# A change to a kernel

A Trainium2 kernel in raw Bass. Each change is traced through the code before it is run; then its result is given, and at the end why.

## The inputs

From the reference program:

~~~python
kernel_name = 'mk_flamingo_gated_d1_seqx_r4_d0d2cd'
~~~

The reference program's inputs, by name, type and shape:

~~~text
x: float32 [4, 512, 512]
ctx_512: float32 [4, 512, 128]
g_xattn: float32 [1]
g_ffn: float32 [1]
L0_xattn_W: float32 [1, 256]
L0_xattn_b: float32 [1]
L0_ffn_gate_w: float32 [16, 512]
L0_ffn_gate_up_packed: int32 [16, 64, 768]
L0_ffn_gate_up_scales: float32 [16, 4, 768]
L0_ffn_down_packed: int32 [16, 48, 512]
L0_ffn_down_scales: float32 [16, 3, 512]
L0_ffn_shared_gate_up_packed: int32 [64, 768]
L0_ffn_shared_gate_up_scales: float32 [4, 768]
L0_ffn_shared_down_packed: int32 [48, 512]
L0_ffn_shared_down_scales: float32 [3, 512]
~~~

## The kernel

This version passes the check below. Parts that the changes do not touch are left out, as marked.

~~~python
import math
from contextlib import ExitStack
import concourse.bass as bass
from concourse import mybir
F32, F16 = mybir.dt.float32, mybir.dt.float16
I32, U16 = mybir.dt.int32, mybir.dt.uint16
ALU = mybir.AluOpType
ACT = mybir.ActivationFunctionType
AX = mybir.AxisListType.X
P = 128
LN_EPS = 1e-5
P_ASEM = 0.6
# ... lines 13 to 15 left out
X_SCALE = 2.0 ** 4
W_SCALE = 2.0 ** 8
# ... lines 18 to 20 left out
def gated_xattn_moe(nc, x, ctx_512, g_xattn, g_ffn, xattn_w, xattn_b, gate_w, gu_packed, gu_scales,
                    dn_packed, dn_scales, sh_gu_packed, sh_gu_scales, sh_dn_packed, sh_dn_scales, out):
    B, S, H = x.shape
    D = ctx_512.shape[2]
    E = gu_packed.shape[0]
    GU = gu_packed.shape[2]
    I = GU // 2
    NT = B * S // P
    TB = S // P
    HC = H // P
    IC = I // P
    GR = H // NIB
    G_GU = gu_scales.shape[1]
    RG = P // NIB
    NE = E + 1
    T = B * S
    ROW = H + E
    KMAX = T // P
    SLOTS = T * TOP_K // P + E
    DUMP = T
    assert B == 4
    assert T <= 2048
    assert D == P and H // G_GU == P and I // dn_scales.shape[1] == P and 2 * GR == P
    x_t = x.rearrange("b (i p) h -> b p i h", p=P)
    out_t = out[0:T].rearrange("(b i p) h -> b p i h", b=B, p=P)
    ctx_t = ctx_512.rearrange("b (i p) d -> b p i d", p=P)
# ... lines 47 to 52 stand in the diff
        def psum(name, shape, dt):
            return ctx.enter_context(nc.psum_tensor(name, shape, dt))
        def sem(name):
            return ctx.enter_context(nc.semaphore(name))
        X = sb("X", [P, NT, H], F32)
        xT = sb("xT", [P, NT, 2, HC, P], F16)
        wgu = sb("wgu", [P, 2, 2, HC, GU], F16)
        wdn = sb("wdn", [P, 2, 2, IC, H], F16)
        gu_raw = sb("gu_raw", [P, 2, GU], I32)
        dn_raw = sb("dn_raw", [P, 2, IC, H], I32)
        gu_sc = sb("gu_sc", [P, 2, 2, GU], F16)
        dn_sc = sb("dn_sc", [P, 2, 2, IC, H], F16)
# ... lines 65 to 68 left out
        dn_bits = sb("dn_bits", [P, H], I32)
        dn_code = sb("dn_code", [P, H], F16)
        dn_shift = sb("dn_shift", [P, 1], I32)
# ... lines 72 to 74 left out
        aT = sb("aT", [P, 2, 2, IC, P], F16)
# ... lines 76 to 99 left out
        mix_room = sb("mix_room", [P, 3, 2, H], F32)
        spare, xmix, xn = (mix_room[:, k] for k in range(3))
        sig = xT[:, :].rearrange("p i a c t -> p i (a c t)").bitcast(F32)
# ... lines 103 to 122 left out
        SC_SH, SD_SH = G_GU * GU // P, IC * H // P
        sc_cut = [0, SC_SH, SC_SH * NE, SC_SH * NE + SD_SH, (SC_SH + SD_SH) * NE]
        SCW = sc_cut[-1]
        sc_room = wgu[:, 1].rearrange("p a c n -> p (a c n)")
        sc_all = sc_room[:, 0:2 * SCW].bitcast(F32)
# ... lines 128 to 133 stand in the diff
        place = spare.rearrange("p b h -> p (b h)").bitcast(F16).rearrange("p (q i) -> p q i", i=NT)
        xg = room_b[:, 0:2 * ROW].rearrange("p (b n) -> p b n", b=2)
        at = [2 * ROW]
        def in_room_b(shape, dt):
            n = math.prod(shape[1:])
            piece = room_b[:, at[0]:at[0] + n]
            at[0] += n
            assert at[0] <= B * S
# ... lines 142 to 144 left out
        tok = in_room_b([P, SLOTS], I32)
# ... lines 146 to 152 left out
        pos_i = sb("pos_i", [P, 3, TOP_K, NT], I32)
# ... lines 154 to 163 left out
        tiles_i = sb("tiles_i", [P, E], I32)
        tiles_f = sb("tiles_f", [P, E], F32)
        cum_f = sb("cum_f", [P, E], F32)
        odd_i = sb("odd_i", [P, 1], I32)
# ... lines 168 to 170 left out
        first_tiles_i = sb("first_tiles_i", [P, E], I32)
        pairs_i = sb("pairs_i", [P, 1], I32)
# ... lines 173 to 175 left out
        slot_i = sb("slot_i", [P, SLOTS], I32)
        others_i = sb("others_i", [P, SLOTS], I32)
        iota_s = sb("iota_s", [P, SLOTS], F32)
        idx_g = sb("idx_g", [P, 2], I32)
        idx_s = sb("idx_s", [P, 2], I32)
        wslot = sb("wslot", [P, 2, E], F32)
# ... lines 182 to 188 stand in the diff
        sj_ps = bank[0:4]
        tp_ps = bank[4:6]
        lg_ps = bank[6]
        si_ps = (bank[7], bank[6])
        rt_ps = bank[7]
        xT_ps = bank[7].bitcast(F16)
# ... lines 195 to 197 left out
        ld_sc = sem("ld_sc")
        st_sc_sh = sem("st_sc_sh")
        st_sc = sem("st_sc")
        ld_w = [sem("ld_w0"), sem("ld_w1")]
# ... lines 202 to 234 left out
        at_done = sem("at_done")
        aT_done = sem("aT_done")
        y_done = sem("y_done")
        acc_done = sem("acc_done")
# ... lines 239 to 244 stand in the diff
        sel_ready = sem("sel_ready")
        count_ready = sem("count_ready")
        onehot_ready = sem("onehot_ready")
        values_ready = sem("values_ready")
# ... lines 249 to 258 left out
        yev_done = sem("yev_done")
        added = [sem("added0"), sem("added1")]
        idx_g_ready = sem("idx_g_ready")
        idx_s_ready = sem("idx_s_ready")
        block = ctx.enter_context(nc.Block())
        def chunk_h(ap, c):
            return ap.rearrange("p (q c) -> p c q", c=HC)[:, c, :]
# ... lines 266 to 271 stand in the diff
                    .then_inc(ld_w[buf], 16)
            for t in range(IC):
                sp.dma_start(dn_raw[:, buf, t, :],
                             dp[t * RG:(t + 1) * RG].unsqueeze(1).broadcast_to([RG, NIB, H])).then_inc(ld_w[buf], 16)
        def load_scales(sp, buf, n):
            for hl in range(2):
# ... lines 278 to 293 stand in the diff
                return slice(sc_cut[k], sc_cut[k + 1])
# ... lines 295 to 302 stand in the diff
                sp.dma_start(X[:, b * TB:(b + 1) * TB, :], x_t[b]).then_inc(ld_x[b], 16)
            load_ctx(0)
            load_x(0)
            for b in range(1, B):
                load_ctx(b)
            load_x(1)
            sp.wait_ge(vs, SPLIT_STEPS)
# ... lines 310 to 317 stand in the diff
            load_scales(sp, 0, 0)
            sp.wait_ge(ld_w[0], 16 * LOADS)
# ... lines 320 to 326 stand in the diff
                sp.wait_ge(xl_ready, i + 1)
                sp.dma_start(rows_dram[i * P:(i + 1) * P, 0:H],
                             xhl[:, i % ROWS_AHEAD].rearrange("p a h -> p (a h)").bitcast(F32))\
                    .then_inc(st_rows[i % ROWS_AHEAD], 16)
            sp.wait_ge(pool_const, POOL_CONST)
            sp.dma_start(rows_dram[T:T + P, :].rearrange("p (a n) -> p a n", a=4),
                         zeros[:, :].unsqueeze(1).broadcast_to([P, 4, ROW // 4])).then_inc(rows_zero, 16)
            sp.dma_start(out[T:T + P, :].rearrange("p (a n) -> p a n", a=4),
                         zeros[:, 0:H // 4].unsqueeze(1).broadcast_to([P, 4, H // 4])).then_inc(st_out, 16)
            sp.wait_ge(cw_ready, 1)
            sp.dma_start(rows_dram[0:T, H:ROW].rearrange("(i p) e -> p i e", p=P), cw[:, :, :])\
                .then_inc(st_cw, 16)
            sp.wait_ge(dq_ready, 1)
            load_expert(sp, gu_packed[1], dn_packed[1], 0, 2)
# ... lines 341 to 355 stand in the diff
            nc.gpsimd.memset(ones[:, :], 1.0).then_inc(pool_const, 1)
            nc.gpsimd.memset(id32[:, :], 0.0).then_inc(pool_const, 1)
            nc.gpsimd.memset(id16[:, :], 0.0).then_inc(pool_const, 1)
            nc.gpsimd.memset(mhalf[:, :], -0.5).then_inc(pool_const, 1)
# ... lines 360 to 363 left out
            for dst, pattern, base, mult in ((token1[:, :], [[P, NT]], 1, 1), (dump_row[:, :], [[0, 1]], DUMP + 1, 1),
                                             (iota_s[:, :], [[1, SLOTS]], 0, 0),
                                             (before_s[:, :], [[16, SLOTS // 2], [16, 2]], 0, 0)):
                nc.gpsimd.iota(dst, pattern, base=base, channel_multiplier=mult,
# ... lines 368 to 376 left out
            def inverse_std(k, b):
                pool.wait_ge(ve_ready[k], b + 1)
                cols = slice(b * TB, (b + 1) * TB)
                nc.gpsimd.tensor_tensor(rstd[:, k, cols], veps[:, k, cols], mhalf[:, cols], ALU.pow).then_inc(rstd_ready[k], 1)
            def scaled_x(b):
                pool.wait_ge(ln_ready, b + 1)
                for i in range(b * TB, (b + 1) * TB):
                    nc.gpsimd.tensor_scalar(X[:, i, :], X[:, i, :], lnA[:, i:i + 1], lnB[:, i:i + 1],
                                            ALU.mult, ALU.add).then_inc(xmix_ready, 1)
            def norm_factors(b):
                pool.wait_ge(rstd_ready[1], b + 1)
                at = slice(b * TB, (b + 1) * TB)
                nc.gpsimd.tensor_scalar(xs2[:, at], rstd[:, 1, at], X_SCALE, None, ALU.mult).then_inc(xs2_ready, 1)
                nc.gpsimd.tensor_scalar(xm2[:, at], rstd[:, 1, at], -X_SCALE, None, ALU.mult).then_inc(xs2_ready, 1)
                pool.wait_ge(xs2_ready, 3 * b + 2)
                nc.gpsimd.tensor_tensor(xm2[:, at], xm2[:, at], mv2[:, at, 0], ALU.mult).then_inc(xs2_ready, 1)
# ... lines 393 to 429 left out
            def gather(s, b):
# ... lines 431 to 434 left out
                nc.gpsimd.tensor_copy(idx_g[:, b:b + 1], tok[:, bass.ds(s, 1)]).then_inc(idx_g_ready, 1)
                pool.wait_ge(idx_g_ready, s + 1)
                hold_wait()
                nc.gpsimd.indirect_dma_start(xg[:, b, :], None, rows_dram[:, :],
                                             bass.IndirectOffsetOnAxis(idx_g[:, b:b + 1], 0)).then_inc(xg_ld[b], 16)
            def add(s, b):
                pool.wait_ge(st_out, 16 * (B + 1))
                if not isinstance(s, int) or s >= 2:
                    pool.wait_ge(added[b], 8 * (s - b))
                nc.gpsimd.tensor_copy(idx_s[:, b:b + 1], tok[:, bass.ds(s, 1)]).then_inc(idx_s_ready, 1)
                pool.wait_ge(idx_s_ready, s + 1)
                if isinstance(s, int):
                    if s >= 1:
                        pool.wait_ge(added[1 - b], 8 * (s + b))
                else:
                    others = pool.value_load(others_i[0:1, bass.ds(s, 1)], min_val=16, max_val=8 * SLOTS)
                    pool.wait_ge(added[1 - b], others)
                pool.wait_ge(yev_done, s + 1)
                hold_wait()
                nc.gpsimd.indirect_dma_start(out[:, :], bass.IndirectOffsetOnAxis(idx_s[:, b:b + 1], 0), y_sb[:, b, :],
                                             None, compute_op=ALU.add).then_inc(added[b], 16)
# ... lines 456 to 458 left out
            inner = pool.value_load(pairs_i[0:1, 0:1], min_val=E // 2 - 2, max_val=SLOTS // 2 - 2)
# ... lines 460 to 468 left out
            for b in range(2):
                pool.wait_ge(added[b], 16 * inner + 32)
        @block.scalar
        def _(a):
# ... lines 473 to 475 left out
            a.dma_start(bias[:, :], xattn_b.unsqueeze(0).broadcast_to([P, 1])).then_inc(ld_const, 16)
            a.dma_start(gates[:, 0:1], g_xattn.unsqueeze(0).broadcast_to([P, 1])).then_inc(ld_const, 16)
            a.dma_start(gates[:, 1:2], g_ffn.unsqueeze(0).broadcast_to([P, 1])).then_inc(ld_const, 16)
# ... lines 479 to 481 left out
            def copy_ctxT(b):
                a.wait_ge(ctxT_ps_ready, b + 1)
                nc.scalar.activation(ctxT[:, b, :], tp_ps[b % 2][:, :], ACT.Copy).then_inc(ctxT_ready, 1)
# ... lines 485 to 490 left out
            def high_x(i):
# ... lines 492 to 495 left out
                nc.scalar.activation(xhl[:, i % ROWS_AHEAD, 0, :], X[:, i, :], ACT.Identity, scale=xs2[:, i:i + 1],
# ... lines 497 to 499 left out
                nc.scalar.activation(xn[:, i % 2, :], X[:, i, :], ACT.Identity, scale=xs2[:, i:i + 1],
                                     bias=xm2[:, i:i + 1]).then_inc(xn_ready, 1)
            def copy_xT(i):
                a.wait_ge(xT_ps_ready, i + 1)
                nc.scalar.activation(xT[:, i].rearrange("p a c t -> p (a c t)"), xT_ps, ACT.Copy).then_inc(xT_ready, 1)
# ... lines 505 to 509 left out
            for hl in range(2):
                a.wait_ge(gwT_ps_ready, hl + 1)
                nc.scalar.activation(gwT[:, :, hl * E:(hl + 1) * E],
                                     tp_ps[hl][:, 0:HC * E // 2].bitcast(F16).rearrange("p (c e) -> p c e", e=E),
                                     ACT.Copy).then_inc(gwT_ready, 1)
# ... lines 515 to 524 left out
            def gate(s, b):
                a.wait_ge(gu_done, s + 1)
                if not isinstance(s, int) or s >= 2:
                    a.wait_ge(act_done, s - 1)
                nc.scalar.activation(sg[:, b, :], g_ps[b][:, 0:I], ACT.Silu,
                                     scale=1.0 / (X_SCALE * W_SCALE)).then_inc(sg_done, 1)
            def high_halves(s, b):
                a.wait_ge(act_done, s + 1)
                if not isinstance(s, int) or s >= 2:
                    a.wait_ge(at_done, s - 1)
                nc.scalar.activation(acth[:, b, 0, :], act[:, b, :], ACT.Copy).then_inc(ah_done, 1)
            def copy_aT(s, b):
                a.wait_ge(at_done, s + 1)
                if not isinstance(s, int) or s >= 2:
                    a.wait_ge(y_done, s - 1)
                nc.scalar.activation(aT[:, b].rearrange("p a c t -> p (a c t)"), at_ps, ACT.Copy).then_inc(aT_done, 1)
            def take_rows(r, b):
                a.wait_ge(xg_ld[b], 8 * (r - b) + 16)
                if not isinstance(r, int) or r >= 2:
                    a.wait_ge(act_done, NT + r - 1)
                nc.scalar.activation(wslot[:, b, :], xg[:, b, H:ROW], ACT.Copy).then_inc(wslot_done, 1)
                a.wait_ge(tx_done, r + 1)
# ... lines 547 to 557 stand in the diff
            for i in range(2, NT):
                copy_aT(i - 1, (i - 1) % 2)
                if i in WITH_X:
                    copy_xT(2 * i - 2)
                if i == 11:
                    a.wait_ge(lsub_ready, 1)
                    nc.scalar.activation(r_exp[:, :, :], lg[:, :, :], ACT.Exp, scale=1.0 / (X_SCALE * R_SCALE)).then_inc(exp_ready, 1)
# ... lines 565 to 576 left out
                if i == 9:
                    a.wait_ge(lg_ps_ready, NT)
                    nc.scalar.activation(lgh[:, :, :], lg_ps[:, :].rearrange("p (t k e) -> p t k e", k=2, e=E)[:, :, 1, :],
                                         ACT.Copy).then_inc(lgh_ready, 1)
            a.wait_ge(route_ready, 2)
            inner = a.value_load(pairs_i[0:1, 0:1], min_val=E // 2 - 2, max_val=SLOTS // 2 - 2)
            def slot(r, b, rows=True):
                copy_aT(r + (NT - 1), 1 - b)
# ... lines 585 to 592 stand in the diff
                slot(2 * j, 0)
                slot(2 * j + 1, 1)
# ... lines 595 to 601 stand in the diff
            def step(ins, wait=True):
                count[0] += 1
                ins.then_inc(vs, 1)
                if wait:
# ... lines 606 to 618 stand in the diff
            step(nc.vector.tensor_scalar(dn_shift[:, :], dn_shift[:, :], NIB - 1, 2, ALU.bitwise_and,
                                         ALU.logical_shift_left), wait=False)
            def norm_stats(st, agg, k, b):
                tiles = range(b * TB, (b + 1) * TB)
                for i in tiles:
                    step(nc.vector.bn_stats(st[:, i, :], X[:, i, :]), wait=i == tiles[-1])
                for i in tiles:
                    step(nc.vector.bn_aggr(agg[:, i, :], st[:, i, :]), wait=i == tiles[-1])
                nc.vector.tensor_scalar(veps[:, k, b * TB:(b + 1) * TB], agg[:, b * TB:(b + 1) * TB, 1], LN_EPS, None,
                                        ALU.add).then_inc(ve_ready[k], 1)
            def split_gates():
                step(nc.vector.tensor_scalar(gws[:, :], gws[:, :], R_SCALE, None, ALU.mult))
# ... lines 631 to 633 left out
                step(nc.vector.tensor_scalar(tg[:, 2:3], tg[:, 0:1], P_ASEM, None, ALU.mult), wait=False)
                step(nc.vector.tensor_scalar(tg[:, 3:4], tg[:, 0:1], 1.0 - P_ASEM, None, ALU.mult), wait=False)
                step(nc.vector.tensor_scalar(shared_w[:, :], tg[:, 1:2], 1.0 / (X_SCALE * W_SCALE), None, ALU.mult))
            def x_factors(b):
                v.wait_ge(rstd_ready[0], b + 1)
                at = slice(b * TB, (b + 1) * TB)
                step(nc.vector.tensor_scalar(lnA[:, at], rstd[:, 0, at], tg[:, 3:4], None, ALU.mult))
                step(nc.vector.tensor_tensor(lnB[:, at], lnA[:, at], mv[:, at, 0], ALU.mult))
                step(nc.vector.tensor_scalar(lnB[:, at], lnB[:, at], -1.0, None, ALU.mult), wait=False)
                nc.vector.tensor_scalar(lnA[:, at], lnA[:, at], 1.0, None, ALU.add).then_inc(ln_ready, 1)
            def attend(b):
                for i in range(b * TB, (b + 1) * TB):
                    v.wait_ge(xmix_ready, i + 1)
                    v.wait_ge(sig_ready, i + 1)
                    nc.vector.scalar_tensor_tensor(X[:, i, :], sig[:, i, :], tg[:, 2:3], X[:, i, :],
                                                   ALU.mult, ALU.add).then_inc(x1_ready, 1)
# ... lines 650 to 652 left out
            def route():
                v.wait_ge(lgh_ready, 1)
                step(nc.vector.tensor_tensor(lg[:, :, :], lg_ps[:, :].rearrange("p (t k e) -> p t k e", k=2, e=E)[:, :, 0, :],
                                             lgh[:, :, :], ALU.add))
                for i in range(NT):
                    step(nc.vector.max(top8[:, i, :], lg[:, i, :]), wait=(i == NT - 1))
                kth = top8[:, :, TOP_K - 1:TOP_K].broadcast_to([P, NT, E])
                step(nc.vector.tensor_tensor(r_gt[:, :, :], lg[:, :, :], kth, ALU.is_gt), wait=False)
                step(nc.vector.tensor_tensor(r_eq[:, :, :], lg[:, :, :], kth, ALU.is_equal))
                nc.vector.tensor_tensor(lg[:, :, :], lg[:, :, :], top8[:, :, 0:1].broadcast_to([P, NT, E]),
                                        ALU.subtract).then_inc(lsub_ready, 1)
                step(nc.vector.tensor_reduce(r_need[:, :], r_gt[:, :, :], AX, ALU.add), wait=False)
                step(nc.vector.tensor_tensor_scan(r_run[:, :, :].rearrange("p t e -> p (t e)"),
                                                  r_keep[:, :, :].rearrange("p t e -> p (t e)"),
                                                  r_eq[:, :, :].rearrange("p t e -> p (t e)"), 0.0, ALU.mult, ALU.add))
# ... lines 668 to 671 left out
                nc.vector.tensor_tensor(sel, r_gt[:, :, :], r_eq[:, :, :], ALU.add).then_inc(sel_ready, 1)
            def token_weights():
# ... lines 674 to 679 left out
                nc.vector.tensor_tensor(cw[:, :, :], r_exp[:, :, :], r_sum[:, :].unsqueeze(2).broadcast_to([P, NT, E]),
                                        ALU.mult).then_inc(cw_ready, 1)
            def ranks():
                v.wait_ge(count_ready, 1)
                step(nc.vector.tensor_tensor_scan(r_run[:, :, :].rearrange("p e i -> p (e i)"),
                                                  r_keep[:, :, :].rearrange("p e i -> p (e i)"),
                                                  rt_ps[:, NT * E:2 * NT * E], 0.0, ALU.mult, ALU.add))
                step(nc.vector.tensor_tensor(rank, r_run[:, :, :],
                                             rt_ps[:, 0:NT * E].rearrange("p (e i) -> p e i", i=NT), ALU.add))
            def positions():
                step(nc.vector.tensor_scalar(start_f[:, :], first_f[:, :], float(P), 1.0, ALU.mult, ALU.add))
                step(nc.vector.tensor_tensor(rank, rank, start_f[:, :].unsqueeze(2).broadcast_to([P, E, NT]), ALU.add))
                step(nc.vector.tensor_tensor(g_pos, rank.rearrange("p e i -> p i e"), sel, ALU.mult))
                for i in range(NT):
                    step(nc.vector.max(top8[:, i, :], g_pos[:, i, :]), wait=i == NT - 1)
                step(nc.vector.tensor_scalar(pos_i[:, 0], top8[:, :, 0:TOP_K].rearrange("p i j -> p j i"), -1.0, None, ALU.add))
                step(nc.vector.tensor_scalar(pos_i[:, 1], pos_i[:, 0], 7, None, ALU.logical_shift_right), wait=False)
                step(nc.vector.tensor_scalar(pos_i[:, 2], pos_i[:, 0], P - 1, None, ALU.bitwise_and))
                step(nc.vector.tensor_copy(pos_slot[:, :, :], pos_i[:, 1]), wait=False)
                step(nc.vector.tensor_copy(pos_row[:, :, :], pos_i[:, 2]))
            def tables():
                step(nc.vector.tensor_scalar(tiles_i[:, :], r_run[:, :, NT - 1], float(P - 1), None, ALU.add))
                step(nc.vector.tensor_scalar(tiles_i[:, :], tiles_i[:, :], 7, None, ALU.logical_shift_right))
                step(nc.vector.tensor_scalar(tiles_f[:, :], tiles_i[:, :], 1.0, None, ALU.max))
                step(nc.vector.tensor_tensor_scan(cum_f[:, :], ones[:, 0:E], tiles_f[:, :], 0.0, ALU.mult, ALU.add))
                step(nc.vector.tensor_tensor(first_f[:, :], cum_f[:, :], tiles_f[:, :], ALU.subtract))
            def last_tables():
                step(nc.vector.tensor_copy(odd_i[:, :], cum_f[:, E - 1:E]))
                step(nc.vector.tensor_scalar(odd_i[:, :], odd_i[:, :], 1, None, ALU.bitwise_and))
                step(nc.vector.tensor_copy(odd_f[:, :], odd_i[:, :]))
                step(nc.vector.tensor_tensor(tiles_f[:, E - 1:E], tiles_f[:, E - 1:E], odd_f[:, :], ALU.add), wait=False)
                step(nc.vector.tensor_tensor(odd_f[:, :], cum_f[:, E - 1:E], odd_f[:, :], ALU.add))
                step(nc.vector.tensor_scalar(pairs_i[:, :], odd_f[:, :], 0.5, -2.0, ALU.mult, ALU.add), wait=False)
                step(nc.vector.scalar_tensor_tensor(first_tiles_i[:, :], first_f[:, :], float(TILES_ROOM), tiles_f[:, :],
                                                    ALU.mult, ALU.add))
            def slot_tables(part):
                by_expert = [P, SLOTS, E]
                if part == 0:
                    step(nc.vector.tensor_tensor(slot_ge, iota_s[:, :].unsqueeze(2).broadcast_to(by_expert),
                                                 cum_f[:, :].unsqueeze(1).broadcast_to(by_expert), ALU.is_ge))
                else:
                    step(nc.vector.tensor_reduce(slot_f[:, :], slot_ge, AX, ALU.add))
                    step(nc.vector.tensor_scalar(slot_i[:, :], slot_f[:, :], float(E - 1), None, ALU.min), wait=False)
                    step(nc.vector.memset(first_of_expert[:, 0:1], 0.0), wait=False)
                    step(nc.vector.tensor_tensor(first_of_expert[:, 1:], slot_f[:, 1:], slot_f[:, :-1], ALU.subtract))
                    step(nc.vector.tensor_tensor(first_of_expert[:, :], first_of_expert[:, :], before_s[:, :], ALU.mult))
                    step(nc.vector.tensor_scalar(others_i[:, :], first_of_expert[:, :], 16.0, None, ALU.max))
                    nc.vector.memset(tick[:, 0:1], 0.0).then_inc(route_ready, 1)
            def lists():
                v.wait_ge(list_ready, TOP_K)
                ps = rt_ps[:, 0:SLOTS]
                step(nc.vector.tensor_scalar(tok0, ps, 0.0, None, ALU.is_equal))
                step(nc.vector.scalar_tensor_tensor(tokf, tok0, dump_row[:, 0:1], ps, ALU.mult, ALU.add))
                step(nc.vector.tensor_scalar(tok, tokf, -1.0, None, ALU.add))
                nc.vector.memset(tick[:, 0:1], 0.0).then_inc(route_ready, 1)
# ... lines 735 to 752 stand in the diff
                    ins.then_inc(dqs, 1)
                    if wait:
                        v.wait_ge(dqs, done + at[0])
                v.wait_ge(dqs, done)
                if g is not None:
                    c = HC - 1 - g
                    if g == 0:
                        link(nc.vector.tensor_scalar(dq_sign[:, :], gu_half[:, :], 0x8000, None, ALU.bitwise_and), wait=False)
                        link(nc.vector.tensor_scalar(dq_mag[:, :], gu_half[:, :], 3, 0x0E00, ALU.logical_shift_right,
                                                     ALU.bitwise_and), wait=d is None)
                    else:
                        link(nc.vector.tensor_scalar(dq_sign[:, :], gu_half[:, :], 4 * g, 0x8000, ALU.logical_shift_left,
                                                     ALU.bitwise_and), wait=False)
                        link(nc.vector.tensor_scalar(dq_mag[:, :], gu_half[:, :], 4 * g - 3, 0x0E00, ALU.logical_shift_left,
                                                     ALU.bitwise_and), wait=d is None)
                if fill:
                    fill()
                if d is not None:
                    cols = slice(d * COLS, (d + 1) * COLS) if isinstance(d, int) else bass.ds(d * COLS, COLS)
                    raw = dn_raw[:, buf].rearrange("p t n -> p (t n)")[:, cols]
                    link(nc.vector.tensor_scalar(dn_bits[:, 0:COLS], raw, dn_shift[:, 0:1], None,
                                                 ALU.logical_shift_left))
                if g is not None:
                    link(nc.vector.tensor_tensor(dq_mag[:, :], dq_mag[:, :], dq_sign[:, :], ALU.bitwise_or),
                         wait=d is None)
                if d is not None:
                    link(nc.vector.tensor_scalar(dn_bits[:, 0:COLS], dn_bits[:, 0:COLS], 3, 0x8E000000 - (1 << 32),
                                                 ALU.arith_shift_right, ALU.bitwise_and))
                if g is not None:
                    link(nc.vector.tensor_scalar(dq_code[:, :], dq_mag[:, :].bitcast(F16), CODE_SCALE, None, ALU.mult),
                         wait=d is None)
                if d is not None:
                    link(nc.vector.tensor_scalar(dn_code[:, 0:COLS],
                                                 dn_bits[:, 0:COLS].bitcast(F16).rearrange("p (n f) -> p n f", f=2)[:, :, 1],
                                                 CODE_SCALE, None, ALU.mult))
                if g is not None:
                    for hl in range(2):
                        link(nc.vector.tensor_tensor(wgu[:, buf, hl, c, :], dq_code[:, :], gu_sc[:, buf, hl, :], ALU.mult),
                             wait=False)
                if d is not None:
# ... lines 793 to 807 stand in the diff
                v.wait_ge(dqs, n * N_STEPS + 1 + G_STEPS + (PARTS - 1) * (G_STEPS + D_STEPS))
                nc.vector.memset(tick[:, 0:1], 0.0).then_inc(dqg_ready, 1)
                if not isinstance(n, int) or n < E:
                    take_words(n + 1, 1 - buf)
            def end_dequant(n):
                v.wait_ge(dqs, end_of(n))
# ... lines 814 to 817 left out
            def row_scores(b):
                v.wait_ge(si_ps_ready, b + 1)
                at = slice(b * TB, (b + 1) * TB)
                nc.vector.tensor_scalar(si[:, at], si_ps[b % 2][:, at], bias[:, 0:1], None, ALU.add).then_inc(si_ready, 1)
# ... lines 822 to 833 left out
            for k in range(PARTS):
                dequant(0, 0, k, None)
            v.wait_ge(dqs, 1 + PARTS * G_STEPS)
            nc.vector.memset(tick[:, 0:1], 0.0).then_inc(dqg_ready, 1)
            def activations(s, b, weight):
                if not isinstance(s, int) or s >= 2:
                    v.wait_ge(at_done, s - 1)
                v.wait_ge(sg_done, s + 1)
                nc.vector.scalar_tensor_tensor(act[:, b, :], gu_ps[:, 2 + b, 0:I], weight, sg[:, b, :], ALU.mult,
                                               ALU.mult).then_inc(act_done, 1)
            def low_halves(s, b):
                v.wait_ge(ah_done, s + 1)
                nc.vector.tensor_tensor(acth[:, b, 1, :], act[:, b, :], acth[:, b, 0, :], ALU.subtract).then_inc(al_done, 1)
            def add_y(i):
                v.wait_ge(y_done, i + 1)
                nc.vector.scalar_tensor_tensor(X[:, i, :], y_ps[0][:, :], 1.0 / W_SCALE, X[:, i, :], ALU.mult,
                                               ALU.add).then_inc(acc_done, 1)
            def first_weights(k):
                if k == 0:
                    dequant(1, 1, 0, None)
                elif k < PARTS:
# ... lines 855 to 860 left out
            def mark(j):
# ... lines 862 to 868 left out
                step(nc.vector.tensor_tensor(values[:, j % 2], pos_slot[:, j, :].unsqueeze(1).broadcast_to(by_slot),
                                             slot_place[:, :, :], ALU.is_equal), wait=False)
                nc.vector.tensor_tensor(onehot[:, j % 2], pos_row[:, j, :].unsqueeze(1).broadcast_to([P, P, NT]), place,
                                        ALU.is_equal).then_inc(onehot_ready, 1)
                v.wait_ge(vs, count[0])
                nc.vector.tensor_tensor(values[:, j % 2], token1[:, :].unsqueeze(1).broadcast_to(by_slot), values[:, j % 2],
                                        ALU.mult).then_inc(values_ready, 1)
            def after_shared_slot(i):
# ... lines 877 to 912 left out
                if i == NT - 1:
                    first_weights(PARTS)
            for d in range(PARTS):
                if d % 2 == 0:
                    dequant(0, 0, None, d)
                else:
# ... lines 919 to 925 stand in the diff
            add_y(0)
            second_stats(1)
            for i in range(2, NT):
                activations(i, i % 2, shared_w[:, 0:1])
                add_y(i - 1)
                low_halves(i, i % 2)
                after_shared_slot(i)
            def head(r, e):
# ... lines 934 to 961 stand in the diff
                with v.If(tiles > PARTS - 1):
                    routed_slot(first + PARTS - 1, e)
                dequant(n, buf_next, None, PARTS - 1)
                end_dequant(n)
                with v.If(tiles > PARTS):
                    with v.Fori(PARTS, tiles) as k:
                        routed_slot(first + k, e)
                if not isinstance(e, int) or e < E - 2:
# ... lines 970 to 979 left out
        def _(pe):
# ... lines 981 to 1009 left out
            for hl in range(2):
                dst = tp_ps[hl][:, 0:HC * E // 2].bitcast(F16)
                for c in range(HC):
                    mm = nc.tensor.transpose(dst[:, c * E:(c + 1) * E], chunk_h(gw_hl[:, hl, :], c), id16[0:E, 0:E])
# ... lines 1014 to 1022 left out
            def route(i):
                pe.wait_ge(xT_ready, i + 1)
                for k in range(2 * HC):
                    mm = nc.tensor.matmul(lg_ps[:, i * 2 * E:(i + 1) * 2 * E], xT[:, i, k // HC, k % HC, :], gwT[:, k % HC, :],
                                          start=(k == 0), stop=(k == 2 * HC - 1))
                mm.then_inc(lg_ps_ready, 1)
            def gate_up(s, b, x, w, half):
                if half == 0 and (not isinstance(s, int) or s >= 2):
                    pe.wait_ge(act_done, s - 1)
                for c in range(half * HC // 2, (half + 1) * HC // 2):
                    for xp, wp in ((0, 0), (0, 1), (1, 0)):
                        for ps, col in ((g_ps, 0), (u_ps, I)):
                            mm = nc.tensor.matmul(ps[b][:, 0:I], x(xp * HC + c), wgu[:, w, wp, c, col:col + I],
                                                  start=(c == 0 and xp == 0 and wp == 0),
# ... lines 1037 to 1039 left out
            def transpose_act(s, b):
                pe.wait_ge(ah_done, s + 1)
                pe.wait_ge(al_done, s + 1)
                if not isinstance(s, int) or s >= 1:
                    pe.wait_ge(aT_done, s)
                for hl in range(2):
                    for t in range(IC):
                        k = hl * IC + t
                        mm = nc.tensor.transpose(at_ps[:, k * P:(k + 1) * P], acth[:, b, hl, t * P:(t + 1) * P], id16[:, :])
                mm.then_inc(at_done, 1)
            def down(s, b, w):
                pe.wait_ge(aT_done, s + 1)
                shared = isinstance(s, int) and s < NT
                if isinstance(s, int) and 1 <= s <= NT:
                    pe.wait_ge(acc_done, s)
# ... lines 1055 to 1064 stand in the diff
                pe.wait_ge(xg_ld[b], 8 * (r - b) + 16)
                if not isinstance(r, int) or r >= 1:
                    pe.wait_ge(xTs_done, r)
                halves = xg[:, b, 0:H].bitcast(F16).rearrange("p (a h) -> p a h", a=2)
# ... lines 1069 to 1071 left out
            def count():
# ... lines 1073 to 1083 left out
            def shared_gate_up(i, half):
                gate_up(i, i % 2, lambda k: xT[:, i, k // HC, k % HC, :], 0, half)
# ... lines 1086 to 1124 left out
            inner = pe.value_load(pairs_i[0:1, 0:1], min_val=E // 2 - 2, max_val=SLOTS // 2 - 2)
# ... lines 1126 to 1173 left out
~~~

## The check

Each version is built for the chip and then run in the instruction-level simulator with its race detector on. The run must end, and the outputs must be finite and agree with the reference within bounds. A version can fail by a data race, a semaphore race, a deadlock, NaN or inf, wrong values, a read of memory that it has not written, or a refusal by the build. The simulator fills memory that was never written with NaN and refuses most reads of bytes that still belong to an earlier tile. The race detector takes semaphore waits and drains, with what follows from them, as order. Queue order serves between TensorE's matmuls and transposes, except in the row-tile case below; on another engine it does not order a compute instruction's write after an earlier compute instruction's read, whatever the distance. It also counts as data races, when nothing orders them, two engines on one PSUM bank and 32-partition quadrant, reads included; two matmuls from different row tiles of one tiling mode into one bank and quadrant; and two Pool instructions in which different Q7 cores both read or both write the same 16 partitions, the cores being counted from each operand's start partition. A wait on an engine's compute instruction covers its earlier compute instructions. Most reads of SBUF or PSUM bytes last written under another tensor's name are refused, padding included.

## Change 1, to the kernel above

~~~diff
--- before.py
+++ after.py
@@ -47,6 +47,7 @@
     gu_s_dram = nc.dram_tensor("gu_scale_halves", (2, NE, G_GU, GU), F16, kind="Internal").ap()
     rows_dram = nc.dram_tensor("token_rows", (T + P, ROW), F32, kind="Internal").ap()
     dn_s_dram = nc.dram_tensor("dn_scale_halves", (2, NE, IC, H), F16, kind="Internal").ap()
+    lead_dram = nc.dram_tensor("dn_lead_scales", (E, H), F32, kind="Internal").ap()
     with ExitStack() as ctx:
         def sb(name, shape, dt):
             return ctx.enter_context(nc.sbuf_tensor(name, shape, dt))
@@ -128,6 +129,14 @@
         sc_top = sc_room[:, 2 * SCW:4 * SCW].bitcast(F32)
         sc_rest = sc_room[:, 4 * SCW:6 * SCW].bitcast(F32)
         sc_h = sc_room[:, 4 * SCW:6 * SCW].rearrange("p (a n) -> p a n", a=2)
+        HB = H * E // P
+        assert sc_cut[4] - sc_cut[3] == IC * HB
+        def by_chunk(ap):
+            return ap[:, sc_cut[3]:sc_cut[4]].rearrange("p (t n) -> p t n", t=IC)
+        dn_all = by_chunk(sc_all)
+        lead_room = sc_room[:, 6 * SCW:6 * SCW + 2 * 8 * HB].bitcast(F32).rearrange("p (k n) -> p k n", k=8)
+        lead_s = sb("lead_s", [P, HB], F32)
+        lead_y = xT[:, :].rearrange("p i a c t -> p (i a c t)")[:, 0:4 * 2 * H].bitcast(F32).rearrange("p (k n) -> p k n", k=4)
         onehot = room_a[:, :].bitcast(F16).rearrange("p (b q i) -> p b q i", b=2, i=NT)
         values = mix_room[:, 1:3].rearrange("p k b h -> p (k b h)").bitcast(F16)[:, 0:2 * SLOTS * NT]\
             .rearrange("p (b s i) -> p b s i", b=2, i=NT)
@@ -182,7 +191,10 @@
         xTs = xn.rearrange("p b h -> p (b h)").bitcast(F16).rearrange("p (b n) -> p b n", b=2)
         y_sb = xmix
         gu_ps = psum("gu_ps", [P, 4, 512], F32)
-        bank = [gu_ps[:, i, :] for i in range(4)] + [psum(f"bank{i}", [P, 512], F32)[:, :] for i in range(4, 8)]
+        bank4 = psum("bank4", [P, 512], F32)
+        y_pair = psum("y_pair", [P, 2, 512], F32)
+        bank7 = psum("bank7", [P, 512], F32)
+        bank = [gu_ps[:, i, :] for i in range(4)] + [bank4[:, :], y_pair[:, 0, :], y_pair[:, 1, :], bank7[:, :]]
         g_ps, u_ps = bank[0:2], bank[2:4]
         at_ps = bank[4][:, 0:IC * P].bitcast(F16)
         y_ps = bank[5:7]
@@ -239,6 +251,7 @@
         vs = sem("vector_step")
         dqs = sem("dequant_step")
         st_out = sem("st_out")
+        ld_lead = sem("ld_lead")
         st_rows = [sem(f"st_rows{k}") for k in range(ROWS_AHEAD)]
         st_cw = sem("st_cw")
         rows_zero = sem("rows_zero")
@@ -266,6 +279,10 @@
         def load_expert(sp, gp, dp, buf, n):
             load_words(sp, gp, dp, buf)
             load_scales(sp, buf, n)
+        def load_lead(sp, n, landed):
+            at_n = bass.ds(n % 4, 1)
+            sp.dma_start(lead_y[:, at_n, :],
+                         lead_dram[bass.ds(n - 1, 1)].unsqueeze(0).broadcast_to([P, 1, H])).then_inc(landed, 16)
         def load_words(sp, gp, dp, buf):
             for f in range(2):
                 sp.dma_start(gu_raw[f:P:2, buf, :].bitcast(U16)[:, 0:2 * GU - f], gp.bitcast(U16)[:, f:])\
@@ -278,16 +295,19 @@
                 sp.dma_start(gu_sc[:, buf, hl, :],
                              gu_s_dram[hl, n].unsqueeze(1).broadcast_to([G_GU, P // G_GU, GU])).then_inc(ld_w[buf], 16)
             for hl in range(2):
-                sp.dma_start(dn_sc[:, buf, hl, :, :],
-                             dn_s_dram[hl, n].unsqueeze(0).broadcast_to([P, IC, H])).then_inc(ld_w[buf], 16)
+                t0 = 0 if hl == 0 or (isinstance(n, int) and n == 0) else 1
+                sp.dma_start(dn_sc[:, buf, hl, t0:, :],
+                             dn_s_dram[hl, n, t0:].unsqueeze(0).broadcast_to([P, IC - t0, H])).then_inc(ld_w[buf], 16)
         LOADS = 2 + 2 + IC + 2
-        def loaded(n):
-            return 16 * LOADS * (n // 2 + 1)
+        def loaded(n, buf):
+            if isinstance(n, int) and n < 3:
+                return 16 * LOADS * (n // 2 + 1)
+            return 16 * ((LOADS + 1) * (n // 2 + 1) - (2 - buf))
         POOL_CONST = 15
         LEAD = 64
         lead = sb("lead", [P, LEAD], F16)
         WITH_X = range(3, NT // 2 + 1)
-        SPLIT_STEPS = 5
+        SPLIT_STEPS = 22
         @block.sync
         def _(sp):
             def columns(k):
@@ -295,8 +315,10 @@
             def spread(ap, k):
                 return ap.rearrange("(p n) -> p n", n=sc_cut[k + 1] - sc_cut[k])
             for k, ap in enumerate((sh_gu_scales.rearrange("g n -> (g n)"), gu_scales.rearrange("e g n -> (e g n)"),
-                                    sh_dn_scales.rearrange("g n -> (g n)"), dn_scales.rearrange("e g n -> (e g n)"))):
+                                    sh_dn_scales.rearrange("g n -> (g n)"))):
                 sp.dma_start(sc_all[:, columns(k)], spread(ap, k)).then_inc(ld_sc, 16)
+            for t in range(IC):
+                sp.dma_start(dn_all[:, t, :], dn_scales[:, t, :].rearrange("e (b n) -> e b n", n=HB)).then_inc(ld_sc, 16)
             def load_ctx(b):
                 sp.dma_start(ctxs[:, b * TB:(b + 1) * TB, :], ctx_t[b]).then_inc(ld_ctx[b], 16)
             def load_x(b):
@@ -310,8 +332,15 @@
             for part, done in ((0, st_sc_sh), (1, st_sc)):
                 for k, dram in ((part, gu_s_dram), (2 + part, dn_s_dram)):
                     for hl in range(2):
+                        if k == 3:
+                            for t in range(hl, IC):
+                                sp.dma_start(dram[hl, 1:, t, :].rearrange("e (b n) -> e b n", n=HB),
+                                             by_chunk(sc_h[:, hl])[:, t, :]).then_inc(done, 16)
+                            continue
                         flat = dram[hl, part:1 + part * E].rearrange("e g n -> (e g n)")
                         sp.dma_start(spread(flat, k), sc_h[:, hl, columns(k)]).then_inc(done, 16)
+                if part == 1:
+                    sp.dma_start(lead_dram.rearrange("e (b n) -> (e b) n", n=HB), lead_s[:, :]).then_inc(done, 16)
                 if part == 0:
                     load_words(sp, sh_gu_packed, sh_dn_packed, 0)
             sp.wait_ge(st_sc_sh, 64)
@@ -320,7 +349,7 @@
             for b in range(2, B):
                 load_x(b)
             load_words(sp, gu_packed[0], dn_packed[0], 1)
-            sp.wait_ge(st_sc, 64)
+            sp.wait_ge(st_sc, 16 * (2 + 5 + 1))
             load_scales(sp, 1, 1)
             for i in range(NT):
                 sp.wait_ge(xh_ready, i + 1)
@@ -341,15 +370,21 @@
             for b in range(B):
                 sp.wait_ge(acc_done, (b + 1) * TB)
                 sp.dma_start(out_t[b], X[:, b * TB:(b + 1) * TB, :]).then_inc(st_out, 16)
+            for n in (1, 2):
+                load_lead(sp, n, ld_lead)
             sp.wait_ge(dq_ready, 2)
             load_expert(sp, gu_packed[2], dn_packed[2], 1, 3)
+            load_lead(sp, 3, ld_w[1])
             with sp.Fori(1, E // 2 - 1) as h:
                 sp.wait_ge(dq_ready, 2 * h + 1)
                 load_expert(sp, gu_packed[2 * h + 1], dn_packed[2 * h + 1], 0, 2 * h + 2)
+                load_lead(sp, 2 * h + 2, ld_w[0])
                 sp.wait_ge(dq_ready, 2 * h + 2)
                 load_expert(sp, gu_packed[2 * h + 2], dn_packed[2 * h + 2], 1, 2 * h + 3)
+                load_lead(sp, 2 * h + 3, ld_w[1])
             sp.wait_ge(dq_ready, E - 1)
             load_expert(sp, gu_packed[E - 1], dn_packed[E - 1], 0, E)
+            load_lead(sp, E, ld_w[0])
             sp.wait_ge(st_out, 16 * (B + 1))
         @block.gpsimd
         def _(pool):
@@ -547,11 +582,6 @@
                 if not isinstance(r, int) or r >= 2:
                     a.wait_ge(gu_done, NT + r - 1)
                 nc.scalar.activation(xTs[:, b, :], xT_ps, ACT.Copy).then_inc(xTs_done, 1)
-            def take_y(r, b):
-                a.wait_ge(y_done, NT + r + 1)
-                if not isinstance(r, int) or r >= 2:
-                    a.wait_ge(added[b], 8 * (r - b))
-                nc.scalar.activation(y_sb[:, b, :], y_ps[b][:, :], ACT.Copy, scale=1.0 / W_SCALE).then_inc(yev_done, 1)
             for i in range(2):
                 activate(i, i)
             copy_aT(0, 0)
@@ -585,8 +615,6 @@
                 if rows:
                     take_rows(r + 1, 1 - b)
                 activate(NT + r, b)
-                if not isinstance(r, int) or r >= 1:
-                    take_y(r - 1, 1 - b)
             for r in range(4):
                 slot(r, r % 2)
             with a.Fori(2, inner + 1) as j:
@@ -595,7 +623,6 @@
             slot(2 * inner + 2, 0)
             slot(2 * inner + 3, 1, rows=False)
             copy_aT(2 * inner + 3 + NT, 1)
-            take_y(2 * inner + 3, 1)
         @block.vector
         def _(v):
             count = [0]
@@ -606,13 +633,33 @@
                     v.wait_ge(vs, count[0])
             for k in range(LEAD):
                 nc.vector.memset(lead[:, k:k + 1], 0.0)
-            v.wait_ge(ld_sc, 64)
+            v.wait_ge(ld_sc, 16 * (3 + IC))
+            s0, s1, s2 = (dn_all[:, t, :] for t in range(IC))
+            e_rest, e_lead, reach, keep, up, own, other, inv = (lead_room[:, k, :] for k in range(8))
+            TINY, DEEP = 2.0 ** -100, 2.0 ** -20
+            step(nc.vector.tensor_scalar(e_rest.bitcast(I32), s1.bitcast(I32), 0x7F800000, None, ALU.bitwise_and))
+            step(nc.vector.tensor_scalar(up.bitcast(I32), s2.bitcast(I32), 0x7F800000, None, ALU.bitwise_and), wait=False)
+            step(nc.vector.tensor_scalar(e_lead.bitcast(I32), s0.bitcast(I32), 0x7F800000, None, ALU.bitwise_and), wait=False)
+            step(nc.vector.tensor_tensor(e_rest, e_rest, up, ALU.max))
+            step(nc.vector.tensor_scalar(e_rest, e_rest, TINY, None, ALU.max))
+            step(nc.vector.scalar_tensor_tensor(keep, e_rest, DEEP, e_lead, ALU.mult, ALU.is_le), wait=False)
+            step(nc.vector.scalar_tensor_tensor(reach, e_rest, DEEP, e_lead, ALU.mult, ALU.max))
+            step(nc.vector.reciprocal(up, reach))
+            step(nc.vector.tensor_tensor(up, up, e_rest, ALU.mult))
+            step(nc.vector.scalar_tensor_tensor(own, up, 1.0, s0, ALU.max, ALU.mult), wait=False)
+            step(nc.vector.tensor_scalar(other, keep, -1.0, 1.0, ALU.mult, ALU.add))
+            step(nc.vector.tensor_tensor(own, own, keep, ALU.mult), wait=False)
+            step(nc.vector.tensor_tensor(other, other, e_rest, ALU.mult))
+            step(nc.vector.tensor_tensor(own, own, other, ALU.add))
+            step(nc.vector.reciprocal(inv, own))
+            step(nc.vector.tensor_scalar(lead_s[:, :], own, 1.0 / W_SCALE, None, ALU.mult), wait=False)
+            step(nc.vector.tensor_tensor(dn_all, dn_all, inv.unsqueeze(1).broadcast_to([P, IC, HB]), ALU.mult))
             step(nc.vector.tensor_scalar(sc_top, sc_all, SPLITTER, None, ALU.mult))
             step(nc.vector.tensor_tensor(sc_rest, sc_top, sc_all, ALU.subtract))
             step(nc.vector.tensor_tensor(sc_top, sc_top, sc_rest, ALU.subtract))
             step(nc.vector.tensor_scalar(sc_h[:, 0, :], sc_top, W_SCALE, None, ALU.mult))
             step(nc.vector.scalar_tensor_tensor(sc_h[:, 1, :], sc_all, W_SCALE, sc_h[:, 0, :], ALU.mult, ALU.subtract))
-            assert count[0] == SPLIT_STEPS
+            assert count[0] == SPLIT_STEPS, count
             v.wait_ge(ld_const, 16 * 6)
             v.wait_ge(pool_const, POOL_CONST)
             nc.vector.tensor_scalar(wj_all[:, :], ones[:, :], wij[:, 1:2], None, ALU.mult).then_inc(wj_ready, 1)
@@ -735,18 +782,19 @@
             PARTS = HC
             COLS = IC * H // PARTS
             G_STEPS, D_STEPS = 6, 5
-            N_STEPS = 1 + PARTS * (G_STEPS + D_STEPS)
+            N_STEPS = PARTS * (G_STEPS + D_STEPS)
             def end_of(n):
-                return (n + 1) * N_STEPS + (0 if isinstance(n, int) and n == E else 1)
+                return (n + 1) * N_STEPS + (1 if isinstance(n, int) and n == E else 2)
             def dequant(n, buf, g, d, fill=None, free=None):
-                if isinstance(n, int) and n == 0:
+                shared = isinstance(n, int) and n == 0
+                if shared:
                     done = 1 + g * G_STEPS if d is None else 1 + PARTS * G_STEPS + d * D_STEPS
                 elif d is None:
-                    done = n * N_STEPS + 1
+                    done = n * N_STEPS + 2
                 elif g is None:
                     done = end_of(n) - D_STEPS
                 else:
-                    done = n * N_STEPS + 1 + G_STEPS + d * (G_STEPS + D_STEPS)
+                    done = n * N_STEPS + 2 + G_STEPS + d * (G_STEPS + D_STEPS) - (d >= 1)
                 at = [0]
                 def link(ins, wait=True):
                     at[0] += 1
@@ -793,15 +841,19 @@
                     if free is not None:
                         v.wait_ge(y_done, free)
                     for hl in range(2):
-                        link(nc.vector.tensor_tensor(wdn[:, buf, hl].rearrange("p t n -> p (t n)")[:, cols],
-                                                     dn_code[:, 0:COLS],
-                                                     dn_sc[:, buf, hl].rearrange("p t n -> p (t n)")[:, cols], ALU.mult),
+                        skip = 0 if hl == 0 or shared else max(0, H - d * COLS)
+                        if skip >= COLS:
+                            continue
+                        part = slice(d * COLS + skip, (d + 1) * COLS)
+                        link(nc.vector.tensor_tensor(wdn[:, buf, hl].rearrange("p t n -> p (t n)")[:, part],
+                                                     dn_code[:, skip:COLS],
+                                                     dn_sc[:, buf, hl].rearrange("p t n -> p (t n)")[:, part], ALU.mult),
                              wait=False)
-                assert at[0] == (g is not None) * G_STEPS + (d is not None) * D_STEPS
+                assert at[0] == (g is not None) * G_STEPS + (d is not None) * (D_STEPS - (d == 0 and not shared))
             def take_words(n, buf):
                 if not isinstance(n, int) or n:
-                    v.wait_ge(dqs, n * N_STEPS + 1 - D_STEPS - 1)
-                v.wait_ge(ld_w[buf], loaded(n))
+                    v.wait_ge(dqs, n * N_STEPS + 1 - D_STEPS)
+                v.wait_ge(ld_w[buf], loaded(n, buf))
                 words = gu_raw[:, buf, :].bitcast(U16).rearrange("p (n f) -> p n f", f=2)
                 nc.vector.tensor_copy(gu_half[:, :], words[:, :, 0]).then_inc(dqs, 1)
             def end_gate_up(n, buf):
@@ -919,7 +971,7 @@
                     dequant(0, 0, None, d)
                     activations(d // 2, d // 2, shared_w[:, 0:1])
                     low_halves(d // 2, d // 2)
-            v.wait_ge(dqs, 1 + PARTS * (G_STEPS + D_STEPS))
+            v.wait_ge(dqs, 1 + N_STEPS)
             nc.vector.memset(tick[:, 0:1], 0.0).then_inc(dq_ready, 1)
             take_words(1, 1)
             attend(1)
@@ -934,28 +986,42 @@
                 b = r % 2
                 v.wait_ge(wslot_done, r + 1)
                 activations(r + NT, b, wslot[:, b, bass.ds(e, 1)])
+            def scale_y(r, n):
+                v.wait_ge(y_done, r + NT + 1)
+                v.wait_ge(idx_s_ready, r + 1)
+                at_n = bass.ds(n % 4, 1)
+                nc.vector.tensor_tensor(y_sb[:, r % 2, :], y_pair[:, r % 2, :],
+                                        lead_y[:, at_n, :].rearrange("p k n -> p (k n)"), ALU.mult).then_inc(yev_done, 1)
             def routed_slot(r, e):
                 head(r, e)
                 low_halves(r + NT, r % 2)
+                scale_y(r - 1, e + 1)
             def expert(e, buf_next, add_last=False):
                 at_e = bass.ds(e, 1)
                 both = v.value_load(first_tiles_i[0:1, at_e], min_val=1, max_val=(SLOTS + 1) * TILES_ROOM - 1)
                 first, tiles = both // TILES_ROOM, both % TILES_ROOM
                 n = e + 2
                 if buf_next is None:
-                    routed_slot(first, e)
+                    head(first, e)
+                    low_halves(first + NT, first % 2)
+                    scale_y(first - 1, e)
                     with v.If(tiles > 1):
                         with v.Fori(1, tiles) as k:
                             routed_slot(first + k, e)
+                    scale_y(first + tiles - 1, e + 1)
                     return
                 head(first, e)
                 dequant(n, buf_next, 1, 0, fill=lambda: low_halves(first + NT, first % 2), free=first + NT)
                 if add_last:
                     add_y(NT - 1)
+                    v.wait_ge(ld_lead, 32)
+                else:
+                    scale_y(first - 1, e)
                 for k in range(1, PARTS - 1):
                     with v.If(tiles > k):
                         head(first + k, e)
                         dequant(n, buf_next, k + 1, k, fill=lambda: low_halves(first + k + NT, (first + k) % 2))
+                        scale_y(first + k - 1, e + 1)
                     with v.Else():
                         dequant(n, buf_next, k + 1, k)
                 end_gate_up(n, buf_next)
@@ -1055,10 +1121,11 @@
                 elif not isinstance(s, int) or s >= NT + 2:
                     pe.wait_ge(yev_done, s - 1 - NT)
                 n = 0
-                for t in range(IC):
-                    for ap, wp in ((0, 0), (0, 1), (1, 0)):
+                terms = [(t, ap, wp) for t in range(IC) for ap, wp in ((0, 0), (0, 1), (1, 0))
+                         if shared or t or not wp]
+                for t, ap, wp in terms:
                         mm = nc.tensor.matmul(y_ps[0 if shared else b][:, :], aT[:, b, ap, t, :], wdn[:, w, wp, t, :],
-                                              start=(n == 0), stop=(n == 3 * IC - 1))
+                                              start=(n == 0), stop=(n == len(terms) - 1))
                         n += 1
                 mm.then_inc(y_done, 1)
             def transpose_rows(r, b):
~~~

### Trace

1. The diff, in order.
- DRAM `lead_dram` (E, H), F32.
- Views `dn_all`, `lead_room` (in `wgu[:, 1]`) and `lead_y` (in `xT`); new SBUF tensor `lead_s`.
- PSUM banks 5 and 6 become one tensor, `y_pair`.
- Semaphore `ld_lead`; `load_lead`; shorter `dn_sc` loads; `loaded(n, buf)`; `SPLIT_STEPS = 22`.
- SP: scale loads by chunk, stores by chunk, the lead store, `st_sc` wait 128, lead loads.
- ScalarE: `take_y` and its calls removed.
- VectorE: 17 new steps on `lead_room`; new `dqs` arithmetic; the low-half product skipped for chunk 0; `scale_y`.
- TensorE: `down` omits (t=0, wp=1) for routed slots.

2. Shapes. `s0, s1, s2` gives IC = 3. `take_y` copied a bank of 512 into rows of H, so take H = 512, HC = PARTS = 4, COLS = 384. `rt_ps[:, NT * E:2 * NT * E]` must fit 512 columns, so with NT = 16, E is at most 16. For E = 16: HB = 64, SCW = 36 * 17 = 612, and `lead_room` ends at 3672 + 1024 = 4696 of 6144 F16 elements. It fits. The added `lead_s` is 256 bytes per partition; that growth is small.

3. Scale loads and stores. The scale loads are 3 + IC = 6 DMAs, and `v.wait_ge(ld_sc, 16 * (3 + IC))` matches. In part 1 the stores are 2 for gate/up, 3 + 2 for `k == 3` and 1 for the lead, so 8, matching `16 * (2 + 5 + 1)`. Part 0 stays at 4, matching 64. SP stores `lead_s` only after `sp.wait_ge(vs, SPLIT_STEPS)`. Count of the new steps: 17, plus the old 5, gives 22. The assertion holds.

4. Is the unstored low half of chunk 0 ever read? Loads for n >= 1 take `t0 = 1` at hl = 1. In `dequant`, d = 0 gives skip = 512 >= 384, so `continue`. d = 1 gives skip = 128, so columns 512 to 767 only. d = 2 and 3 skip nothing. `if shared or t or not wp` drops the matching matmul. `start` and `stop` use n = 0 and n = len(terms) - 1 = 7. This closes.

5. `dqs` counts. n = 0 ends at 1 + 44 = 45; `take_words(1)` makes 46 = 1 * 44 + 2. After g = 0: 52. After (g = 1, d = 0): 52 + 6 + 4 = 62, and the formula for d = 1 gives 46 + 6 + 11 - 1 = 62. The mark in `end_gate_up(1)` is 44 + 1 + 6 + 33 = 84, and the actual count is 52 + 33 - 1 = 84. `take_words(2)` waits 88 + 1 - 5 = 84 and makes 85; the last part adds 5, giving 90 = `end_of(1)`. For n = E no further take occurs, so 1 replaces 2. These agree.

6. Load counts. LOADS = 9. n = 3 on `ld_w[1]`: 9 + 10 = 19, formula 10 * 2 - 1 = 19. n = 4 on `ld_w[0]`: 9 + 9 + 10 = 28, formula 30 - 2 = 28. n = 5: 29, formula 30 - 1. Leads 1 and 2 go to `ld_lead`, waited at 32. The Trainium skill warns that an intermediate DMA semaphore value names no finished transfer; each wait here is for the full total issued so far.

7. Is `lead_y` loaded over live `xT` rows 0 to 3? SP first waits `acc_done` 16. `add_y` waited `y_done`, and that wait covers earlier matmuls. The later `v.wait_ge(ld_lead, 32)` comes after `add_y(NT - 1)`, so no cycle forms. Slot reuse: lead 5 overwrites slot 1 after `dq_ready` 4, signalled at the end of expert 1. Expert 0's last use is `scale_y(first - 1, e)` with e = 1, earlier on VectorE and covered by that wait. This closes.

8. `scale_y(r, n)`. It waits `y_done` r + NT + 1 before reading bank 5 or 6, and it has one PSUM input and one SBUF input, which the Trainium skill allows (PSUM page: at most one tensor input from PSUM). Before writing `y_sb`, it waits `idx_s_ready` r + 1; Pool makes that increment after its `added[b]` wait, so the earlier scatter from that half is done. `down` for slot r waits `yev_done` r - 1, met by the scale of slot r - 2 in trip r - 1. The last slot is handled by `scale_y(first + tiles - 1, e + 1)`. No circular wait shows in the printed lines.

9. The new VectorE prelude, instruction by instruction. `step` attaches `then_inc(vs, 1)` and waits only if `wait` is true.
- Step 1 writes `e_rest` and waits for `vs` 1.
- Step 2 writes `up.bitcast(I32)` from s2 with `wait=False`.
- Step 3 writes `e_lead.bitcast(I32)` with `wait=False`.
- Step 4 is `tensor_tensor(e_rest, e_rest, up, ALU.max)`, which reads `up`.
Is there any wait for `vs` 2 before step 4? The last wait executed is for 1; the next, for 4, comes after step 4 has been issued. Step 3 is an ordinary VectorE instruction, neither a drain nor a wait. The read of `up` is therefore not ordered after its write.

10. Does the intervening step 3 save it? The Trainium skill (VectorE page, the DRAIN section) says that the pipeline flush does not make a same-engine read-after-write safe. It also reports that one intervening VectorE instruction removed the stale read in the measured case. That is an observation about silicon; the check accepts semaphore waits and drains as order and, among compute instructions, grants queue order only to TensorE's matmuls and transposes. The pair is still unordered there. The bytes really overlap: `up` is `lead_room[:, 4, :]` in both, bitcast only. One line of the passing code weakens certainty about the detector: in `last_tables`, `odd_f` is read with `wait=False` and rewritten by the next step. That is a write after a read, not the case here, and it grants no order to a read of fresh data.

11. The rest of the prelude. `keep` (no wait) is first read after the waited `reach` step and the waits that follow. `own` is read after the wait on `other`; the second `own` product is covered by the wait on the second `other`. `inv` waits before its use. `lead_s` is covered by the wait after the `dn_all` product. Only `up` is left uncovered.

12. Numerics. `own` is s0 times a power of two where kept, so s0 / own is a power of two up to reciprocal rounding; dropping its low half costs about 1e-7. No wrong value follows from the scheme itself.

13. Weighing. The counts, lead slots, bank reads and skipped low halves close. The one fault is the read of `up` in step 4 behind a write nothing waits for. It comes in the first VectorE work after the scale loads, on every schedule, ahead of anything else. The forecast is a data race on `lead_room`; the remaining doubt is whether the detector forgives a read one instruction behind its writer.

Verdict before the run: it fails with a data race (chance of passing: 14 in 100).

### Result

The version failed with a data race.

~~~text
RaceCondition: Single-core race (core 0)
READ(wgu) without proper synchronization with prior op WRITE(wgu) which is DVE instruction #66, but this READ is only synchronized with DVE instructions through #65.
Prior Instruction I-1353 : DVE TensorScalarPtr wait:S[vector_step]>=1 out=[dt.int32@wgu_set+5164:[[6144, 128], [1, 64]]] in=[dt.int32@wgu_set+3620:[[6144, 128], [1, 64]], 2139095040] op0=AluOpType.bitwise_and reverse0=False op1=AluOpType.bypass reverse1=False apply_transpose=False is_tensor_scalar_addr=False is_scalar_tensor_tensor=False is_tensor_tensor_scan=False negate_second_output=False  update:S[vector_step]++1
Current Instruction I-1355 : DVE TensorTensor out=[dt.float32@wgu_set+4908:[[6144, 128], [1, 64]]] in=[dt.float32@wgu_set+4908:[[6144, 128], [1, 64]], dt.float32@wgu_set+5164:[[6144, 128], [1, 64]]] op=AluOpType.max  update:S[vector_step]++1
~~~

## Trying a fix

Step 9 found this fault. I-1353 (DVE #66, `wgu_set+5164`) is its unwaited write of `up`; I-1355 is the `ALU.max` that reads it, ordered only through #65. A wait after the `e_lead` step covers both unwaited writes; the rest of the prelude is already covered.

~~~diff
--- before.py
+++ after.py
@@ -640,5 +640,5 @@
             step(nc.vector.tensor_scalar(e_rest.bitcast(I32), s1.bitcast(I32), 0x7F800000, None, ALU.bitwise_and))
             step(nc.vector.tensor_scalar(up.bitcast(I32), s2.bitcast(I32), 0x7F800000, None, ALU.bitwise_and), wait=False)
-            step(nc.vector.tensor_scalar(e_lead.bitcast(I32), s0.bitcast(I32), 0x7F800000, None, ALU.bitwise_and), wait=False)
+            step(nc.vector.tensor_scalar(e_lead.bitcast(I32), s0.bitcast(I32), 0x7F800000, None, ALU.bitwise_and))
             step(nc.vector.tensor_tensor(e_rest, e_rest, up, ALU.max))
             step(nc.vector.tensor_scalar(e_rest, e_rest, TINY, None, ALU.max))
~~~

The wait for `vector_step` 3 now stands between the writes of `up` and `e_lead` and the `ALU.max` step, so that read is ordered. No instruction is added: `SPLIT_STEPS` stays 22 and no space changes. The remaining risk is a fault the early stop hid, in `scale_y`, the lead loads or left-out lines that relied on `take_y`; the printed counts and waits agree, so passing is likely. Chance of passing: 85 in 100.

The patched version passed the check.

The run confirms that a wait for `vs` 3 cures the fault and that nothing hidden stopped the check; the patched version was not run on a chip. With the added wait in place, the kept wait after the first mask is more than the max needs.

## Why change 1 failed

The deciding rule comes from the check: among compute instructions, queue order serves only between TensorE's matmuls and transposes (the row-tile case apart), so a VectorE read of what VectorE wrote needs a drain, or a wait from which its writer's completion follows (such as one that counts its writer or a later VectorE instruction), between the writer and itself. `step` waits after its own instruction, so the wait belonging to the max comes too late. Nothing protected these lines before the change: the three masks are new, and each printed old step of the scale split waits for its own count.

On the chip the case is open. The VectorE page says the DRAIN does not make a same-engine read-after-write safe, yet reports that one intervening VectorE instruction removed the stale read in its measured cases. One stands between here, so harm is not shown (not run), nor is the order guaranteed.

The trace in hindsight. The forecast was right; steps 9 and 10 decided it. Step 13 is false in "a read one instruction behind its writer": the second step writes and the fourth reads, two behind, with one instruction between, as step 10 had said. The 17 new steps, the 22 total, the `dqs` and `ld_w` totals and the skip ranges recount correctly. Step 2's E = 16 began as an assumption; the printed 64 elements and offsets 4908 and 5164 bear it out. Step 7 leans partly on left-out `dq_ready` increments. The failing run settles that the detector does not forgive this distance for a read after a write, and the patched version, with that one wait added, passed.

To carry over. When a run of VectorE steps is added with some waits suppressed, check for each operand that some wait or drain between its write and the read covers the writer, since a wait on the first of several independent writes covers none of the later ones.
